# A change to a kernel

A Trainium2 kernel in raw Bass. Each change is traced through the code before it is run; then its result is given, and at the end why.

## The inputs

From the reference program:

~~~python
kernel_name = 'mk_conv_attn_hybrid_d2_conv_nchw256_r2_608108'
~~~

The reference program's inputs, by name, type and shape:

~~~text
x: float32 [8, 128, 32, 32]
L0_conv_wq: float32 [16, 128]
L0_conv_bq: float32 [16]
L0_conv_wk: float32 [16, 128]
L0_conv_bk: float32 [16]
L0_conv_wv: float32 [128, 128]
L0_conv_bv: float32 [128]
L1_attn_g_in_w: float32 [384, 128]
L1_attn_g_in_b: float32 [384]
L1_attn_g_out_w: float32 [128, 128]
L1_attn_g_out_b: float32 [128]
L1_attn_t_in_w: float32 [384, 128]
L1_attn_t_in_b: float32 [384]
L1_attn_t_out_w: float32 [128, 128]
L1_attn_t_out_b: float32 [128]
L1_attn_fus_w1: float32 [256, 256]
L1_attn_fus_b1: float32 [256]
L1_attn_fus_w2: float32 [128, 256]
L1_attn_fus_b2: float32 [128]
L1_attn_ffn_w1: float32 [256, 128]
L1_attn_ffn_b1: float32 [256]
L1_attn_ffn_w2: float32 [128, 256]
L1_attn_ffn_b2: float32 [128]
L1_attn_gn_g: float32 [128]
L1_attn_gn_b: float32 [128]
L1_attn_fn_g: float32 [128]
L1_attn_fn_b: float32 [128]
L1_ffn_gate_w: float32 [128, 8]
L1_ffn_gate_b: float32 [8]
L1_ffn_w1: float32 [8, 128, 512]
L1_ffn_b1: float32 [8, 512]
L1_ffn_w2: float32 [8, 512, 128]
L1_ffn_b2: float32 [8, 128]
~~~

## The kernel

This version passes the check below. Parts that the changes do not touch are left out, as marked.

~~~python
from contextlib import ExitStack
import numpy as np
import concourse.bass as bass
from concourse import mybir
F32 = mybir.dt.float32
BF16 = mybir.dt.bfloat16
U32 = mybir.dt.uint32
ALU = mybir.AluOpType
ACT = mybir.ActivationFunctionType
AX = mybir.AxisListType
P = 128
B = 8
N = 1024
C = 128
NT = N // P
HT = NT // 2
HN = N // 2
D = 16
HEADS = C // D
# ... lines 20 to 32 left out
KROWS = TERMS * D
# ... lines 34 to 37 left out
CAP = (5 * B * N) // (4 * E)
CT = CAP // P
FF = 512
FC = FF // P
# ... lines 42 to 46 left out
ONEHOT_STEP = 6
ROUTE_STEPS = 23
NORM_STEPS = 5
# ... lines 50 to 76 stand in the diff
    [("o_tokens", q, h) for q in range(QUADS) for h in range(2)]
    + [("o_channels", w, h) for w in range(2) for h in range(2)]
    + [u for h in range(2) for u in [("fuse1", 0, h), ("fuse1", 1, h), ("fuse2", h)]]
# ... lines 80 to 82 left out
TAIL_TURN = {u: n for n, u in enumerate(TAIL_USES)}
TAIL_COUNT = (B - 1) * (len(TAIL_USES) + 2) + 2
# ... lines 85 to 87 left out
END_TURN = {u: n for n, u in enumerate(END_USES)}
# ... lines 89 to 91 left out
PARTS = {
    "score_tile": [("pe", 0.22, 0.22), ("act", 0.54, 0.1)],
    "pv_group": [("pe", 1.0, 0.25)],
    "weights": [("sp", 3.0, 15.0), ("pe", 8.0, 0.2), ("dve", 8.0, 0.2), ("act", 0.1, 0.2)],
# ... lines 96 to 99 left out
    "load_x": [("sp", 0.4, 9.0)],
    "x_tokens": [("pe", 0.5, 0.3), ("act", 0.55, 0.1)],
    "conv_qk": [("pe", 0.9, 0.3), ("act", 1.25, 0.1)],
    "split": [("dve", 1.3, 0.2), ("act", 1.0, 0.2)],
    "split_low0": [("dve", 1.3, 0.2), ("sp", 0.4, 4.5)],
    "split_low": [("dve", 1.3, 0.2), ("sp", 1.3, 4.5)],
    "conv_stacks": [("sp", 5.5, 2.5)],
    "conv_v": [("pe", 0.87, 0.3), ("dve", 0.6, 0.1)],
    "conv_max": [("pe", 0.22, 0.22), ("dve", 0.6, 0.1)],
    "conv_guard": [("dve", 1.2, 0.1), ("pe", 0.1, 0.3), ("act", 0.3, 0.2), ("sp", 2.1, 2.5)],
    "conv_exp": [("pe", 0.22, 0.22), ("act", 0.54, 0.1)],
    "conv_pv": [("pe", 1.85, 0.25), ("dve", 0.5, 0.1)],
    "a_channels": [("pe", 0.45, 0.3), ("act", 0.54, 0.1)],
# ... lines 113 to 120 stand in the diff
    "recall": [("sp", 0.9, 8.5)],
    "bias": [("pool", 4.9, 0.2)],
    "local_dot": [("sp", 0.9, 6.0), ("pool", 3.6, 0.2)],
# ... lines 124 to 165 left out
EARLIER = {"head": 0.0, "maxima": 5.0, "scores": 0.0, "tail": 0.0, "local": 1.0}
# ... lines 167 to 173 left out
class Steps:
    def __init__(self):
        self.steps = []
        self.found = {}
        self.uses = {}
        self.keep_from = None
        self.keeps_on = False
    def add(self, chain, ahead, step, *before, banks=None, at=0.0):
        n = len(self.steps)
        deps = [(self.found[x], None) for x in before if x in self.found]
        held = None
        if banks:
            name, count = banks
            uses = self.uses.setdefault(name, [])
            if len(uses) >= count:
                held = uses[-count]
# ... lines 190 to 195 stand in the diff
        for n, (chain, ahead, step, deps, held, from_) in enumerate(self.steps):
            for k, (engine, time, arrives) in enumerate(PARTS[step[0]]):
                b = set()
                if k:
                    b.add(len(parts) - 1)
# ... lines 201 to 206 left out
                last_in[chain, engine] = len(parts)
                if engine == "pe":
                    part_of[n, "read"] = len(parts) + (1 if k + 1 < len(PARTS[step[0]]) else 0)
                part_of[n, "end"] = len(parts)
                parts.append((engine, time + BESIDES[engine], arrives, (ahead, step)))
                early.append(EARLIER.get(chain, 0.0))
                ready.append(from_)
                before.append(b)
        way = [0.0] * len(parts)
        for k in reversed(range(len(parts))):
            way[k] += parts[k][1] + parts[k][2]
            for b in before[k]:
                way[b] = max(way[b], way[k])
        done, free, orders = {}, {}, {}
        opens, left = [[] for _ in parts], [len(b) for b in before]
        for k, b in enumerate(before):
            for x in b:
                opens[x].append(k)
        todo = [k for k in range(len(parts)) if not left[k]]
        while todo:
            at = {}
            for k in todo:
                at[k] = max([free.get(parts[k][0], 0.0), ready[k]] + [done[b] for b in before[k]])
            first = min(at.values())
            k = min((k for k in at if at[k] <= first + TOGETHER), key=lambda k: (-way[k] - early[k], k))
            engine, time, arrives, step = parts[k]
            gap = at[k] - free.get(engine, 0.0)
            if engine == "pe" and self.keeps_on and step[1][0].startswith("end_") and gap > KEEP_OVER:
                orders[engine].append((step[0], ("end_keep_on", int(gap * KEEP_SHARE / KEEP_TAKES))))
# ... lines 236 to 238 left out
            orders.setdefault(engine, []).append(step)
            todo.remove(k)
            for x in opens[k]:
                left[x] -= 1
                if not left[x]:
                    todo.append(x)
# ... lines 245 to 265 stand in the diff
    s.add("head", a, ("stats_t", h), (a, ("conv_pv", HT * h + HT - 1)))
    s.add("head", a, ("norm_t", h), (a, ("stats_t", h)), (a - 1, ("keep",)))
def conv_half(s, a, h, ps=HEAD_PS):
    for j in range(NT):
        conv_exp(s, a, h, j, ps, (a, ("conv_pv", HT - 1)))
    for i in range(HT * h, HT * h + HT):
        conv_pv(s, a, i, ps)
    conv_norm(s, a, h)
def first_conv(s, a, ps):
    for use in FIRST_CONV:
        if use[0] == "conv_exp":
            conv_exp(s, a, use[1], use[2], ps)
        else:
            conv_pv(s, a, use[1], ps)
            if use[1] % HT == HT - 1:
                conv_norm(s, a, use[1] // HT)
def head_b(s, a, ps=HEAD_PS):
    s.add("head", a, ("keep",), (a, ("norm_t", 1)))
    for h in range(2):
# ... lines 285 to 295 stand in the diff
              (a, ("query_stacks", quad, t // (TILES // 2))), banks=MAX_PS)
    s.add("maxima", a, ("guard", quad), (a, ("max_tile", quad, TILES - 1)), banks=MAX_PS)
    s.add("maxima", a, ("guard_rows", quad), (a, ("guard", quad)),
          (a, ("guard_rows", 0)) if quad else (a - 1, ("guard_rows", 1)))
def scores(s, a, quad):
# ... lines 301 to 307 left out
    for n in range(TILES):
        s.add("scores", a, ("score_tile", quad, n), (a, ("guard_rows", quad)), (a, ("pv_group", quad, n // QH - 2)),
              banks=SCORE_PS)
# ... lines 311 to 313 left out
def local_attention(s, a):
    for g in range(NT // 2):
        s.add("local", a, ("local_dot", g), (a, ("local_out", g - 1)) if g else (a - 1, ("local_out", NT // 2 - 1)),
              (a, ("local_qkv", NT - 2)), (a, ("local_qkv", NT - 1)))
# ... lines 318 to 320 left out
def tail_a(s, a):
    for q in range(QUADS):
        for h in range(2):
            s.add("tail", a, ("o_tokens", q, h), (a, ("o_copy", q, h)), banks=TAIL_PS)
    s.add("tail", a, ("recall",), (a, ("keep",)), (a - 1, ("store_t2",)))
    for w in range(2):
        for h in range(2):
            s.add("tail", a, ("o_channels", w, h), (a, ("o_tokens", 1, 1)),
                  *([(a, ("local_out", NT // 2 - 1))] if w else []), banks=TAIL_PS)
# ... lines 330 to 365 left out
def values(s, a):
    for h in range(2):
        s.add("tail", a, ("global_v", h), (a, ("a_channels", 1)), (a - 1, ("pv_group", 1, GROUPS - 1)), banks=TAIL_PS)
def end_of_half(s, a, h):
    chain, ps = f"end{h}", (f"end{h}", 2)
    def add(name, *args, ps=None, before=()):
        s.add(chain, a, ("end_" + name, h, *args), *before, banks=ps)
# ... lines 373 to 399 left out
def all_steps():
    s = Steps()
    s.add("x", 0, ("load_x",))
    s.add("x", 0, ("weights",))
    head_a(s, 0, EARLY_PS)
    s.add("x", 1, ("load_x",), (0, ("conv_v", 1)))
    first_conv(s, 0, EARLY_PS)
    head_b(s, 0, EARLY_PS)
    stacks(s, 0, 0)
    stacks(s, 0, 1)
    values(s, 0)
    head_a(s, 1, EARLY_PS)
    conv_half(s, 1, 0, EARLY_PS)
    maxima(s, 0, 0)
    for a in range(B):
        if a + 2 < B:
            s.add("x", a + 2, ("load_x",), (a + 1, ("conv_v", 1)))
        if a:
            tail_a(s, a - 1)
            tail_b(s, a - 1)
        local_attention(s, a)
        maxima(s, a, 1)
        if a + 1 < B:
            conv_half(s, a + 1, 1)
            head_b(s, a + 1)
        scores(s, a, 0)
        scores(s, a, 1)
        if a + 1 < B:
            stacks(s, a + 1, 0)
            maxima(s, a + 1, 0)
            stacks(s, a + 1, 1)
            values(s, a + 1)
        if a + 2 < B:
            head_a(s, a + 2)
            conv_half(s, a + 2, 0)
    s.add("tail", B - 1, ("recall",), (B - 1, ("keep",)), (B - 2, ("store_t2",)))
    s.add("tail", B - 1, ("bias",), (B - 1, ("recall",)))
# ... lines 437 to 443 stand in the diff
    x_b = x.rearrange("b c h w -> b c (h w)")
    out_b = out.rearrange("b c h w -> b c (h w)")
    parts_d = nc.dram_tensor("parts_d", [B, 3, 2 * D, N], BF16).ap()
    gparts_d = nc.dram_tensor("gparts_d", [B, 2, HEADS, 3, D, N], BF16).ap()
    kv_d = nc.dram_tensor("kv_d", [B, N + 2 * PAD, 2 * C], F32)
    kv_a = kv_d.ap()
    ql_d = nc.dram_tensor("ql_d", [B, N, C], F32).ap()
    kept_d = nc.dram_tensor("kept_d", [B, 2, P, NT, C], F32).ap()
    t2_d = nc.dram_tensor("t2_d", [B * N, C], F32).ap()
    rows_d = nc.dram_tensor("rows_d", [E * CAP, ROW], F32).ap()
    ctx = ExitStack()
    with ctx:
        def sb(name, shape, dt=F32):
            return ctx.enter_context(nc.sbuf_tensor(name, shape, dt))
        def sem(name):
            return ctx.enter_context(nc.semaphore(name))
        bank = [ctx.enter_context(nc.psum_tensor(f"bank{i}", [P, HN], F32)) for i in range(8)]
        early_ps = [bank[k] for k in EARLY_BANKS]
# ... lines 462 to 475 left out
        cqkT = sb("cqkT", [P, 2 * D])
# ... lines 477 to 494 left out
        split_x = sb("split_x", [P, N])
        parts = sb("parts", [P, 3, N], BF16)
        cq_stack = sb("cq_stack", [P, N], BF16)
        ck_stack = sb("ck_stack", [P, N], BF16)
        cprob = sb("cprob", [P, NT, HN])
        cv_tok = sb("cv_tok", [P, NT, C + 1])
        t_tok = sb("t_tok", [P, NT, C])
        a_tok = sb("a_tok", [P, NT, C])
# ... lines 503 to 563 left out
        w1_e = [m[:, 0:FF] for m in (x_cm, split_x)]
        w2_e = [m[:, FF:2 * FF].rearrange("p (f c) -> p f c", c=C) for m in (x_cm, split_x)]
# ... lines 566 to 568 left out
        odd_e = hid[:, :, :].rearrange("p a b -> p (a b)")[:, 0:3 * HN].rearrange("p (k n) -> p k n", k=3).bitcast(U32)
# ... lines 570 to 572 left out
        end_tanh = [[cprob[:, 2 * h + m, :] for m in range(2)] for h in range(2)]
        end_half = [[cprob[:, 4 + 2 * h + m, :] for m in range(2)] for h in range(2)]
        end_grecip = [sb(f"end_grecip{h}", [P, HT, QH]) for h in range(2)]
        end_mv = [sb(f"end_mv{h}", [P, HT, 2]) for h in range(2)]
        nat = cprob[:, :, :].rearrange("p a b -> p (a b)")
        fin_tok = [m[:, HT * h:HT * h + HT, :] for m in (a_tok, t_old) for h in range(2)]
        fin_cm = [hid[:, k, h * HN:(h + 1) * HN] for k in range(2) for h in range(2)]
# ... lines 580 to 588 left out
        x_in = sem("x_in")
        kept = sem("kept")
        recalled = sem("recalled")
        head_full = sem("head_full")
        head_free = [sem(f"head_free{k}") for k in range(len(EARLY_BANKS))]
        split_step = sem("split_step")
        split_out = sem("split_out")
        gsplit_out = sem("gsplit_out")
        cstacks_in = sem("cstacks_in")
        cguard_step = sem("cguard_step")
        cguard_in = sem("cguard_in")
        cpv_made = sem("cpv_made")
        crecip_made = sem("crecip_made")
# ... lines 602 to 677 left out
        fin_made = [sem(f"fin_made{k}") for k in range(ENDS)]
        fin_out = [sem(f"fin_out{k}") for k in range(ENDS)]
        def after(eng, s, count):
# ... lines 681 to 693 stand in the diff
            return early_ps[k], head_full
        def head_filled(eng, b, use):
            after(eng, head_full, head_turn(b, use) + 1)
# ... lines 697 to 702 left out
            after(eng, head_free[k], n + 1)
        def key_slot(b, quad):
            return k_stack[(QUADS * b + quad) % KEY_SLOTS]
# ... lines 706 to 711 stand in the diff
            if isinstance(b, int) and b == 0 and h == 1:
                return prob[:, :, :, :].rearrange("p a b c -> p (a b) c")
            return cprob[:, :, :]
        def tail_done(eng, b, use):
            after(eng, tail_free, tail_count(b, use) + 1)
        def tail_count(b, use):
            if use[0] == "global_v":
                return (0 if isinstance(b, int) and b == 0 else (b - 1) * (TAIL_TURNS + 2) + 2) + use[1]
# ... lines 720 to 726 left out
        def end_read_once(eng, h, *use):
            n = END_TURN[use]
            eng.wait_ge(end_free[h][n % 2], sum(END_READERS[n % 2:n:2]) + 1)
# ... lines 730 to 736 stand in the diff
        BIAS_ROWS = ["conv", "gq", "gk", "go", "to", "fus0", "fus1", "ffn0", "ffn1"]
        COL = {n: i for i, n in enumerate(BIAS_ROWS)}
        NAT = [("cqk", None, 2 * D), ("cv", wv, P), ("bias", None, len(BIAS_ROWS))]
# ... lines 740 to 759 left out
        TARGET["bias"] = cols[:, 0:len(BIAS_ROWS)]
# ... lines 761 to 765 left out
        def _(sp):
            def n_at(i, rows_=P, first=0):
                return nat[first:first + rows_, i * C:(i + 1) * C]
# ... lines 769 to 792 left out
            loads += [(gn_cols[:, k:k + 1], v.rearrange("(c a) -> c a", a=1)) for k, v in enumerate((gn_g, gn_b))]
            assert len(loads) == WEIGHT_LOADS, len(loads)
            assert first_loads == FIRST_LOADS, first_loads
            sp.dma_start(x_cm[:, :], x_b[0]).then_inc(x_in, 16)
            for dst, src in loads[:FIRST_LOADS]:
                sp.dma_start(dst, src).then_inc(first_in, 16)
            def weights(b):
                for dst, src in loads[FIRST_LOADS:]:
                    sp.dma_start(dst, src).then_inc(weights_in, 16)
            def zero_scratch():
                sp.wait_ge(consts_made, 1)
                for n in range(B):
# ... lines 805 to 809 left out
            def load_x(b):
                if isinstance(b, int) and b == 0:
                    return
                head_filled(sp, b - 1, ("conv_v", 1))
                sp.dma_start(x_cm[:, :], x_b[b]).then_inc(x_in, 16)
            def keep(b):
                after(sp, a_made, (b + 1) * 2)
                sp.dma_start(kept_d[b, 0], t_tok[:, :, :]).then_inc(kept, 16)
                sp.dma_start(kept_d[b, 1], a_tok[:, :, :]).then_inc(kept, 16)
            def recall(b):
                after(sp, kept, (b + 1) * 32)
                sp.dma_start(t_old[:, :, :], kept_d[b, 0]).then_inc(recalled, 16)
                sp.dma_start(a_old[:, :, :], kept_d[b, 1]).then_inc(recalled, 16)
# ... lines 823 to 832 stand in the diff
                after(sp, split_out, b * 16 + 16)
                for r in range(TERMS):
                    sp.dma_start(cq_stack[D * r:D * r + D, :], parts_d[b, Q_PART[r], 0:D, :])\
                      .then_inc(cstacks_in, 16)
                    sp.dma_start(ck_stack[D * r:D * r + D, :], parts_d[b, K_PART[r], D:2 * D, :])\
                      .then_inc(cstacks_in, 16)
                if isinstance(b, int) and b == 0:
                    zero_scratch()
            def conv_guard(b):
                head_done(sp, b, ("conv_guard",))
# ... lines 843 to 845 left out
            def local_qkv(b, i):
                head_done(sp, b, ("local_qkv", i))
# ... lines 848 to 850 left out
            def stack_runs(b, w, st, quad, n, in_sem):
                src = gparts_d[b, w].rearrange("h s d n -> (s d) h n")
                for r, part, k in RUNS[w]:
                    sp.dma_start(st[D * r:D * (r + k), :, n],
                                 src[D * part:D * (part + k), quad * QH:(quad + 1) * QH, n]).then_inc(in_sem, 16)
            def query_stacks(b, quad, h):
                if b:
                    after(sp, score_full, (b - 1) * 2 * TILES + quad * TILES + TILES // 2 * (h + 1))
                after(sp, gsplit_out, b * 96 + 48)
                stack_runs(b, 0, q_stack[quad], quad, slice(h * HN, (h + 1) * HN), queries_in[quad][h])
            def key_stacks(b, quad):
                after(sp, score_full, (2 * b + quad - KEY_SLOTS + 1) * TILES)
                after(sp, gsplit_out, b * 96 + 96)
                stack_runs(b, 1, key_slot(b, quad), quad, slice(0, N), keys_in[quad])
            def guard_rows(b, quad):
                after(sp, max_free, b * 2 * (TILES + 1) + (quad + 1) * (TILES + 1))
                for s in range(3):
                    dst = q_stack[quad][KROWS + s:KROWS + s + 1, :, :].rearrange("a h (t p) -> a (h t) p", p=P)
                    sp.dma_start(dst, gneg_rows[s * QH * NT:(s + 1) * QH * NT, :]).then_inc(guard_in[quad], 16)
            def local_dot(b, g):
                if not (isinstance(b, int) and b == 0 and g == 0):
# ... lines 872 to 889 left out
            walk("sp", dict(end_store=end_store, load_x=load_x, weights=weights, keep=keep, recall=recall, split_low=split_low, split_low0=split_low0, conv_stacks=conv_stacks,
                          conv_guard=conv_guard, local_qkv=local_qkv, key_stacks=key_stacks, query_stacks=query_stacks,
# ... lines 892 to 911 left out
            sp.wait_ge(rows_out, B * NT * 16)
# ... lines 913 to 925 left out
        def _(pool):
# ... lines 927 to 971 left out
            def factors(st, m, scale, shift, stats_sem, free_sem, step_sem, made_sem, n, used):
# ... lines 973 to 990 left out
                tt(shift, m[:, 0, :], scale, ALU.mult).then_inc(made_sem, 1)
# ... lines 992 to 1020 left out
            def bias(b):
# ... lines 1022 to 1070 left out
            pool.wait_ge(t2_out, (B - 1) * 16)
            pool.wait_ge(end_t2_out, 2 * 16)
            for e in range(E):
                for i in range(CT):
                    if i * P % HN == 0:
                        pool.wait_ge(ey_made[i * P // HN], e + 1)
# ... lines 1077 to 1080 left out
        def _(pe):
# ... lines 1082 to 1094 left out
            def weights(b):
# ... lines 1096 to 1100 left out
                for k, w in enumerate("gt"):
                    mm(bank[6 + k][:, 0:2 * C], nat[:, WO[w] * C:(WO[w] + 1) * C], f1T[k], start=True, stop=True)\
                        .then_inc(weights_filled, 1)
                for m in range(2):
                    for k, name in enumerate(("go", "to")):
# ... lines 1106 to 1109 left out
            def x_tokens(b, h):
                ps, full = head_fill(pe, b, ("x_tokens", h))
                after(pe, x_in, (b + 1) * 16)
                for i in range(HT):
                    last = turn(ps[:, i * C:(i + 1) * C], x_cm[:, (HT * h + i) * P:(HT * h + i + 1) * P])
# ... lines 1115 to 1120 stand in the diff
                for i in range(HT):
                    last = mm(ps[:, i * C:(i + 1) * C], x_cm[:, (HT * h + i) * P:(HT * h + i + 1) * P], cvw[:, :],
                              start=True, stop=True)
                last.then_inc(full, 1)
            def conv_max(b, t):
                ps, full = head_fill(pe, b, ("conv_max", t))
# ... lines 1127 to 1129 left out
                mm(ps[:, :], cq_stack[0:KROWS, i * P:(i + 1) * P], ck_stack[0:KROWS, j * HN:(j + 1) * HN],
                   start=True, stop=True).then_inc(full, 1)
            def conv_guard(b):
                ps, full = head_fill(pe, b, ("conv_guard",))
                if isinstance(b, int) and b == 0:
# ... lines 1135 to 1138 left out
            def conv_exp(b, h, j):
                ps, full = head_fill(pe, b, ("conv_exp", h, j))
                if h == 0 and j == 0:
                    after(pe, cguard_in, (b + 1) * 48)
                mm(ps[:, :], ck_stack[0:KM, j * P:(j + 1) * P], cq_stack[0:KM, h * HN:(h + 1) * HN],
                   start=True, stop=True).then_inc(full, 1)
            def conv_pv(b, i):
                ps, full = head_fill(pe, b, ("conv_pv", i))
                if i % HT == 0:
                    head_done(pe, b, ("conv_exp", i // HT, NT - 1))
# ... lines 1149 to 1152 left out
            def a_channels(b, h):
# ... lines 1154 to 1158 left out
            def global_qk(b, w, h):
                ps, full = head_fill(pe, b, ("global_qk", w, h))
                head_done(pe, b, ("a_channels", h))
                mm(ps[:, :], gT[:, w, :], a_cm[:, h * HN:(h + 1) * HN], start=True, stop=True).then_inc(full, 1)
            def local_qkv(b, i):
# ... lines 1164 to 1180 left out
            def max_tile(b, quad, n):
# ... lines 1182 to 1187 left out
                mm(max_ps[max_bank(n)][:, :], q_stack[quad][0:KROWS, h, i * P:(i + 1) * P],
                   key_slot(b, quad)[0:KROWS, h, j * HN:(j + 1) * HN], start=True, stop=True).then_inc(max_full, 1)
# ... lines 1190 to 1194 left out
            def score_tile(b, quad, n):
# ... lines 1196 to 1204 left out
                mm(score_ps[n % 2][:, :], key_slot(b, quad)[0:KM, h, j * P:(j + 1) * P],
                   q_stack[quad][0:KM, h, half * HN:(half + 1) * HN], start=True, stop=True).then_inc(score_full, 1)
# ... lines 1207 to 1281 left out
            def end_fill(h, *use):
# ... lines 1283 to 1287 left out
                else:
                    pe.wait_ge(max_free, B * 2 * (TILES + 1))
# ... lines 1290 to 1362 left out
            walk("pe", dict(end_keep_on=end_keep_on, end_o_tokens=end_o_tokens, end_o_channels=end_o_channels, end_fuse1=end_fuse1,
                          end_fuse2=end_fuse2, end_x1_channels=end_x1_channels, end_ffn1=end_ffn1, end_ffn2=end_ffn2,
                          end_n2_channels=end_n2_channels, end_logits=end_logits, end_ranks=end_ranks, weights=weights, x_tokens=x_tokens, conv_qk=conv_qk, conv_v=conv_v, conv_max=conv_max,
                          conv_guard=conv_guard, conv_exp=conv_exp, conv_pv=conv_pv, a_channels=a_channels,
                          global_qk=global_qk, local_qkv=local_qkv, global_v=global_v, max_tile=max_tile,
# ... lines 1368 to 1414 left out
            with pe.Fori(0, 2 * B // ENDS) as r:
# ... lines 1416 to 1422 left out
        def _(act):
            def to(dst, src, **kw):
                return nc.scalar.activation(dst, src, ACT.Identity if kw else ACT.Copy, **kw)
            act.wait_ge(ident_made, 2)
            to(warm[:, :], ident[:, 0:1])
            act.wait_ge(weights_used, FIRST)
            def weights(b):
                act.wait_ge(weights_used, len(NAT) + 5)
            def x_tokens(b, h):
                ps, free = head_read(act, b, ("x_tokens", h))
                if h == 0 and not (isinstance(b, int) and b == 0):
                    after(act, kept, b * 32)
                to(t_tok[:, HT * h:HT * h + HT, :], ps[:, :].rearrange("p (t c) -> p t c", c=C))\
# ... lines 1436 to 1448 stand in the diff
            def global_qk(b, w, h):
                if w == 0:
                    split_load(b, ("global_qk", w, h), 1, h, C, hcols[:, 0:1], 0.25)
                else:
                    split_load(b, ("global_qk", w, h), 2, h, C, cols[:, COL["gk"]:COL["gk"] + 1], 1.0)
            def conv_guard(b):
                ps, free = head_read(act, b, ("conv_guard",))
                after(act, cguard_in, b * 48)
                to(cneg_rows[:, :], ps[:, :].bitcast(BF16)[0:3 * NT, 0:P]).then_inc(free, 1)
            def conv_exp(b, h, j):
# ... lines 1459 to 1464 stand in the diff
                if h == 0 and not (isinstance(b, int) and b == 0):
                    tail_done(act, b - 1, ("global_v", 1))
                to(a_cm[:, h * HN:(h + 1) * HN], ps[:, :]).then_inc(free, 1)
# ... lines 1468 to 1474 stand in the diff
                return last
            def half(h):
                return slice(HT * h, HT * h + HT)
            def norm_t(b, h):
                if h == 0:
                    after(act, kept, b * 32)
                after(act, norm_rstd, b * 2 + h + 1)
                normalise(a_tok[:, half(h), :], t_tok[:, half(h), :], rstd, shift).then_inc(a_made, 1)
# ... lines 1483 to 1489 left out
            def norm_t2(b, h):
                if h == 0 and not (isinstance(b, int) and b == 0):
                    after(act, rows_out, b * NT * 16)
                tail_normalise(b, 4 + h, x1[:, half(h), :], rows[:, half(h), :])
            def score_tile(b, quad, n):
                after(act, score_full, b * 2 * TILES + quad * TILES + n + 1)
                g, h = n // QH, n % QH
                if h == 0 and not (isinstance(b, int) and b == 0 and quad == 0 and g < 2):
                    after(act, pv_made, b * 2 * GROUPS + quad * GROUPS + g - 1)
                nc.scalar.activation(prob[:, g % 2, h, :], score_ps[n % 2][:, :], ACT.Exp).then_inc(exp_made, 1)
            def o_copy(b, quad, h):
                after(act, pv_made, b * 2 * GROUPS + quad * GROUPS + (h + 1) * NT)
                if not (isinstance(b, int) and b == 0):
                    tail_done(act, b - 1, ("o_tokens", quad, h))
                to(o_raw[:, quad, h, :], o_ps[:, :]).then_inc(o_copied, 1)
            def local_max(b, g):
                after(act, local_step, b * 28 + 7 * g + 4)
                nc.scalar.activation(ls[:, :, :, :], ls[:, :, :, :], ACT.Exp, scale=float(1.0 / np.sqrt(LD)))\
# ... lines 1508 to 1510 left out
            def o_channels(b, w, h):
                tail_wait(b, ("o_channels", w, h))
                to(y_cm[:, w, h * HN:(h + 1) * HN], tail_ps[:, :]).then_inc(tail_free, 1)
            def silu(b, use, count, bias):
# ... lines 1515 to 1518 left out
                to(half_t[:, :], tail_ps[:, :], bias=bias, scale=0.5).then_inc(tail_free, 1)
# ... lines 1520 to 1527 left out
            def n2_channels(b, h):
                tail_wait(b, ("n2_channels", h))
                to(y_cm[:, 1, h * HN:(h + 1) * HN], tail_ps[:, :]).then_inc(tail_free, 1)
# ... lines 1531 to 1533 left out
            def end_o_channels(b, h, w):
                ps, free = end_filled(act, h, "o_channels", w)
                tail_done(act, b - 1, ("logits",) if w else ("ffn1", 1, 1))
                to(y_cm[:, w, h * HN:(h + 1) * HN], ps[:, :]).then_inc(free, 1)
            def end_tanh_of(h, use, m, bias):
                ps, free = end_filled(act, h, use, m)
                nc.scalar.activation(end_tanh[h][m], ps[:, :], ACT.Tanh, bias=bias, scale=0.5).then_inc(free, 1)
# ... lines 1541 to 1550 left out
            def end_n2_channels(b, h):
                ps, free = end_filled(act, h, "n2_channels")
                to(y_cm[:, 1, h * HN:(h + 1) * HN], ps[:, :]).then_inc(free, 1)
# ... lines 1554 to 1557 left out
            walk("act", dict(end_o_channels=end_o_channels, end_fuse1=end_fuse1, end_x1_channels=end_x1_channels,
                           end_ffn1=end_ffn1, end_n2_channels=end_n2_channels, end_ranks=end_ranks, weights=weights, split=split, norm_t=norm_t, norm_u=norm_u, norm_v=norm_v, norm_t2=norm_t2,
                           x_tokens=x_tokens, conv_qk=conv_qk, conv_guard=conv_guard, conv_exp=conv_exp,
                           a_channels=a_channels, global_qk=global_qk, score_tile=score_tile, o_copy=o_copy,
                           local_max=local_max, o_channels=o_channels, fuse1=fuse1, x1_channels=x1_channels, ffn1=ffn1,
                           n2_channels=n2_channels, ranks=ranks))
            def expert_columns(e):
                if e:
                    act.wait_ge(eh_full, e * FC * 3)
                for c, (lo, n) in enumerate(XT_CHUNKS):
                    act.wait_ge(ext_full, e * 3 + c + 1)
                    to(x_e[:, lo:lo + n], bank[c % 2][:, 0:n]).then_inc(ext_free, 1)
            def expert_hidden(e):
                for f in range(FC):
                    for c, (lo, n) in enumerate(XT_CHUNKS):
# ... lines 1573 to 1576 left out
                        nc.scalar.activation(hid_e[f][:, lo:lo + n], bank[2 + u % 4][:, 0:n], ACT.Relu,
                                             bias=b1c[:, e * FC + f:e * FC + f + 1]).then_inc(eh_free, 1)
# ... lines 1579 to 1583 left out
            with act.Fori(0, 2 * B // ENDS) as r:
                for k in range(ENDS):
                    act.wait_ge(fin_full[k], r + 1)
                    act.wait_ge(fin_out[k], r * 16)
                    to(fin_cm[k], bank[k][:, :]).then_inc(fin_made[k], 1)
                    act.wait_ge(fin_made[k], r + 1)
                    act.dma_start(out_b[r * (ENDS // 2) + k // 2, :, k % 2 * HN:(k % 2 + 1) * HN], fin_cm[k])\
                       .then_inc(fin_out[k], 16)
            for k in range(ENDS):
                act.wait_ge(fin_out[k], 2 * B // ENDS * 16)
        @block.vector
        def _(dve):
# ... lines 1596 to 1602 left out
            def weights(b):
# ... lines 1604 to 1606 left out
                for k, w in enumerate((fgT, flT)):
# ... lines 1608 to 1618 left out
                v.tensor_scalar(hcols[:, 1:3], hcols[:, 5:7], 0.5, None, ALU.mult).then_inc(weights_used, 1)
            def split(b, w):
                r = slice(0, 2 * D if w == 0 else C)
# ... lines 1622 to 1632 stand in the diff
                ps, free = head_read(dve, b, ("conv_v", h))
                v.tensor_tensor(cv_tok[:, HT * h:HT * h + HT, 0:C], ps[:, :].rearrange("p (t c) -> p t c", c=C),
                                bc[:, BC["bv"], None, :].to_broadcast([P, HT, C]), ALU.add)\
                    .then_inc(free, 1)
            def conv_max(b, t):
                ps, free = head_read(dve, b, ("conv_max", t))
                v.tensor_reduce(cmax[:, t // 2, t % 2:t % 2 + 1], ps[:, :], AX.X, ALU.max)\
                    .then_inc(free, 1)
            def neg_parts(maxima, neg, rest, parts_, step, n):
                v.tensor_reduce(neg, maxima, AX.X, ALU.max, negate=True).then_inc(step, 1)
                after(dve, step, n + 1)
                v.tensor_copy(parts_[:, 0, :], neg).then_inc(step, 1)
                after(dve, step, n + 2)
                v.tensor_tensor(rest, neg, parts_[:, 0, :], ALU.subtract).then_inc(step, 1)
                after(dve, step, n + 3)
                v.tensor_copy(parts_[:, 1, :], rest).then_inc(step, 1)
                after(dve, step, n + 4)
                v.tensor_tensor(rest, rest, parts_[:, 1, :], ALU.subtract).then_inc(step, 1)
                after(dve, step, n + 5)
                v.tensor_copy(parts_[:, 2, :], rest).then_inc(step, 1)
            def conv_guard(b):
                head_done(dve, b, ("conv_max", 2 * NT - 1))
                if isinstance(b, int) and b == 0:
                    dve.wait_ge(consts_made, 2)
                neg_parts(cmax[:, :, :], cneg[:, :], crest[:, :], cneg_parts, cguard_step, b * 6)
            def conv_pv(b, i):
                ps, free = head_read(dve, b, ("conv_pv", i))
                v.reciprocal(crecip[:, i:i + 1], ps[:, C:C + 1]).then_inc(crecip_made, 1)
                after(dve, crecip_made, b * NT + i + 1)
                if i == 0:
                    head_done(dve, b, ("x_tokens", 1))
# ... lines 1664 to 1673 left out
            def local_qkv(b, i):
# ... lines 1675 to 1680 left out
            def global_v(b, h):
# ... lines 1682 to 1684 left out
                v.tensor_tensor(v_tok[:, HT * h:HT * h + HT, :, 0:D],
                                tail_ps[:, :].rearrange("p (t h d) -> p t h d", h=HEADS, d=D),
                                bc[:, BC["gv"], :].rearrange("p (h d) -> p h d", d=D)[:, None, :, :]
                                .to_broadcast([P, HT, HEADS, D]), ALU.add).then_inc(tail_free, 1)
# ... lines 1689 to 1708 left out
            def o_tokens(b, quad, h):
# ... lines 1710 to 1712 left out
                v.reciprocal(grecip[:, :, :], ps[:, :, :, D]).then_inc(grecip_made, 1)
# ... lines 1714 to 1717 left out
            def local_max(b, g):
# ... lines 1719 to 1730 left out
                v.tensor_tensor(ls[:, :, :, :], ls[:, :, :, :], lmx[:, :, None, :].to_broadcast([P, 2, WIN, LH]),
                                ALU.subtract).then_inc(local_step, 1)
# ... lines 1733 to 1828 left out
            def end_o_tokens(b, h, quad):
                ps, free = end_filled(dve, h, "o_tokens", quad)
                ps = ps[:, :].rearrange("p (t h c) -> p t h c", h=QH, c=CG)
                v.reciprocal(end_grecip[h][:, :, :], ps[:, :, :, D]).then_inc(end_recip[h], 1)
                dve.wait_ge(end_recip[h], quad + 1)
                v.tensor_tensor(og_tok[:, HT * h:HT * h + HT, quad, :, :], ps[:, :, :, 0:D],
                                end_grecip[h][:, :, :, None].to_broadcast([P, HT, QH, D]), ALU.mult).then_inc(free, 1)
            def end_silu(h, use, m, bias, n):
# ... lines 1837 to 1841 left out
                v.tensor_scalar(end_half[h][m], ps[:, :], 0.5, bias, ALU.mult, ALU.add).then_inc(free, 1)
# ... lines 1843 to 2008 left out
~~~

## The check

Each version is built for the chip and then run in the instruction-level simulator with its race detector on. The run must end, and the outputs must be finite and agree with the reference within bounds. A version can fail by a data race, a semaphore race, a deadlock, NaN or inf, wrong values, a read of memory that it has not written, or a refusal by the build. The simulator fills memory that was never written with NaN and refuses most reads of bytes that still belong to an earlier tile. The race detector takes semaphore waits and drains, with what follows from them, as order. Queue order serves between TensorE's matmuls and transposes, except in the row-tile case below; on another engine it does not order a compute instruction's write after an earlier compute instruction's read, whatever the distance. It also counts as data races, when nothing orders them, two engines on one PSUM bank and 32-partition quadrant, reads included; two matmuls from different row tiles of one tiling mode into one bank and quadrant; and two Pool instructions in which different Q7 cores both read or both write the same 16 partitions, the cores being counted from each operand's start partition. A wait on an engine's compute instruction covers its earlier compute instructions. Most reads of SBUF or PSUM bytes last written under another tensor's name are refused, padding included.

## Change 1, to the kernel above

~~~diff
--- before.py
+++ after.py
@@ -50,27 +50,10 @@
 SCRATCH_LOADS = 2 * B + E * CT // NT
 XT_CHUNKS = [(0, 512), (512, 512), (1024, 256)]
 MASKED = -1.0e30
-LOCAL_AFTER = [range(0, 2), range(2, NT)]
-HEAD_USES = (
-    [("conv_qk", h) for h in range(2)] + [("x_tokens", h) for h in range(2)]
-    + [("conv_v", h) for h in range(2)] + [("conv_max", t) for t in range(2 * NT)] + [("conv_guard",)]
-    + [u for h in range(2) for u in
-       [("conv_exp", h, j) for j in range(NT)] + [("conv_pv", i) for i in range(HT * h, HT * h + HT)]]
-    + [("a_channels", h) for h in range(2)]
-    + [u for w in range(2) for u in
-       [("global_qk", w, h) for h in range(2)] + [("local_qkv", i) for i in LOCAL_AFTER[w]]]
-)
-HEAD_TURN = {u: n for n, u in enumerate(HEAD_USES)}
-HEAD_TURNS = len(HEAD_USES)
 FIRST_CONV = ([("conv_exp", 0, j) for j in range(NT)]
               + [u for i in range(HT) for u in (("conv_exp", 1, 2 * i), ("conv_exp", 1, 2 * i + 1), ("conv_pv", i))]
               + [("conv_pv", i) for i in range(HT, NT)])
-FIRST_HEAD_TURN = dict(HEAD_TURN)
-FIRST_HEAD_TURN.update({u: HEAD_TURN["conv_exp", 0, 0] + n for n, u in enumerate(FIRST_CONV)})
-assert sorted(FIRST_HEAD_TURN.values()) == list(range(HEAD_TURNS))
 EARLY_BANKS = [0, 4, 5]
-EARLY_USES = HEAD_TURNS + HEAD_TURN["conv_pv", HT - 1] + 1
-EARLY_ON = [len(range(k, EARLY_USES, len(EARLY_BANKS))) for k in range(len(EARLY_BANKS))]
 ENDS = 4
 MAX_BANKS = 3
 TAIL_USES = (
@@ -113,8 +96,8 @@
     "keep": [("sp", 1.0, 4.0)],
     "global_qk": [("pe", 0.88, 0.3), ("act", 1.2, 0.1)],
     "local_qkv": [("pe", 0.65, 0.3), ("dve", 0.5, 0.2), ("sp", 0.9, 2.5)],
-    "key_stacks": [("sp", 1.4, 8.0)],
-    "query_stacks": [("sp", 1.4, 6.0)],
+    "key_stacks": [("sp", 1.4, 5.2)],
+    "query_stacks": [("sp", 1.4, 3.2)],
     "global_v": [("pe", 0.88, 0.3), ("dve", 0.6, 0.1)],
     "o_tokens": [("pe", 0.46, 0.3), ("dve", 0.65, 0.1)],
     "o_channels": [("pe", 0.45, 0.3), ("act", 0.54, 0.1)],
@@ -190,6 +173,8 @@
             uses.append(n)
         self.steps.append((chain, ahead, step, deps, held, at))
         self.found[ahead, step] = n
+    def turns(self, banks):
+        return {(self.steps[n][1], self.steps[n][2]): k for k, n in enumerate(self.uses[banks])}
     def plan(self):
         parts, before = [], []
         part_of, last_in, early, ready = {}, {}, [], []
@@ -245,21 +230,30 @@
         return orders
 HEAD_PS, EARLY_PS = ("head", 1), ("head", len(EARLY_BANKS))
 TAIL_PS, MAX_PS, SCORE_PS = ("tail", 1), ("max", 3), ("score", 2)
+def split_of(s, a, w, low, after):
+    s.add("split", a, ("split", w), (a, after))
+    s.add("split", a, low, (a, ("split", w)))
 def head_a(s, a, ps=HEAD_PS):
     for h in range(2):
-        s.add("head", a, ("conv_qk", h), (a, ("load_x",)), (a - 1, ("split_low", 2)), banks=ps)
-    s.add("head", a, ("split", 0), (a, ("conv_qk", 1)))
-    s.add("head", a, ("split_low0",), (a, ("split", 0)))
-    s.add("head", a, ("conv_stacks",), (a, ("split_low0",)))
+        s.add("head", a, ("conv_qk", h), (a, ("load_x",)), (a - 1, ("keep",)), banks=ps)
+    split_of(s, a, 0, ("split_low0",), ("conv_qk", 1))
+    s.add("split", a, ("conv_stacks",), (a, ("split_low0",)), (a - 1, ("conv_exp", 1, NT - 1)))
     for h in range(2):
         s.add("head", a, ("x_tokens", h), (a, ("load_x",)), (a - 1, ("keep",)), banks=ps)
     for h in range(2):
         s.add("head", a, ("conv_v", h), banks=ps)
+    if a:
+        local_rows(s, a - 1, ps)
     for t in range(2 * NT):
         s.add("head", a, ("conv_max", t), (a, ("conv_stacks",)), banks=ps)
     s.add("head", a, ("conv_guard",), (a, ("conv_max", 2 * NT - 1)), banks=ps)
+def local_rows(s, a, ps):
+    for i in range(NT):
+        s.add("head", a, ("local_qkv", i), (a, ("a_channels", 1)),
+              (a, ("local_qkv", i - 2)) if i >= 2 else (a - 1, ("local_qkv", i + NT - 2)), banks=ps)
 def conv_exp(s, a, h, j, ps, *before):
-    s.add("head", a, ("conv_exp", h, j), (a, ("conv_guard",)), (a, ("weights",)), *before, banks=ps)
+    s.add("head", a, ("conv_exp", h, j), (a, ("conv_guard",)), (a, ("weights",)), (a - 1, ("split_low", 1)),
+          *before, banks=ps)
 def conv_pv(s, a, i, ps):
     s.add("head", a, ("conv_pv", i), (a, ("conv_exp", i // HT, NT - 1)), banks=ps)
 def conv_norm(s, a, h):
@@ -285,11 +279,11 @@
         s.add("head", a, ("a_channels", h), (a, ("norm_t", h)), (a - 1, ("global_v", 1)), banks=ps)
     for w in range(2):
         for h in range(2):
-            s.add("head", a, ("global_qk", w, h), (a, ("a_channels", h)), (a, ("split_low", 1) if w else ("split_low0",)), banks=ps)
-        s.add("head", a, ("split", 1 + w), (a, ("global_qk", w, 1)))
-        s.add("head", a, ("split_low", 1 + w), (a, ("split", 1 + w)))
-        for i in LOCAL_AFTER[w]:
-            s.add("head", a, ("local_qkv", i), (a, ("a_channels", 1)), (a, ("local_qkv", i - 2)), banks=ps)
+            s.add("head", a, ("global_qk", w, h), (a, ("a_channels", h)),
+                  *([(a - 1, ("split_low", 2)), (a, ("split_low0",))] if w else []), banks=ps)
+        split_of(s, a, 1 + w, ("split_low", 1 + w), ("global_qk", w, 1))
+    if a == B - 1:
+        local_rows(s, a, ps)
 def maxima(s, a, quad):
     for t in range(TILES):
         s.add("maxima", a, ("max_tile", quad, t), (a, ("key_stacks", quad)),
@@ -437,7 +431,7 @@
     for h in range(2):
         end_of_half(s, B - 1, h)
     s.keep_from = (B - 1, ("pv_group", 1, GROUPS - 1))
-    return s.plan()
+    return s.plan(), s.turns("head")
 def hybrid_kernel(nc, x, wq, bq, wk, bk, wv, bv, g_in_w, g_in_b, g_out_w, g_out_b, t_in_w, t_in_b, t_out_w,
                   t_out_b, fus_w1, fus_b1, fus_w2, fus_b2, ffn_w1, ffn_b1, ffn_w2, ffn_b2, gn_g, gn_b, fn_g,
                   fn_b, gate_w, gate_b, w1, b1, w2, b2, out):
@@ -681,13 +675,12 @@
             if not isinstance(count, int) or count > 0:
                 eng.wait_ge(s, count)
         def head_turn(b, use):
-            first = isinstance(b, int) and b == 0
-            return b * HEAD_TURNS + (FIRST_HEAD_TURN if first else HEAD_TURN)[use]
+            return head_turns[b, use]
         def head_seat(b, use):
             n = head_turn(b, use)
-            if isinstance(n, int) and n < EARLY_USES:
+            if n < EARLY_USES:
                 return n % len(EARLY_BANKS), n // len(EARLY_BANKS)
-            return 0, b * HEAD_TURNS + (HEAD_TURN[use] - sum(EARLY_ON[1:]))
+            return 0, n - sum(EARLY_ON[1:])
         def head_fill(pe, b, use):
             k, n = head_seat(b, use)
             after(pe, head_free[k], n)
@@ -706,6 +699,14 @@
         def max_at(n):
             half, m = n // (TILES // 2), n % (TILES // 2)
             return m // NT, HT * half + m % NT // 2, m % 2
+        flat = cprob[:, :, :].rearrange("p a b -> p (a b)")
+        def split_home(b, w):
+            if w == 1:
+                return flat[:, 0:3 * HN].bitcast(BF16).rearrange("p (s n) -> p s n", s=3), flat[:, 3 * HN:5 * HN]
+            if w == 0 and b:
+                return (flat[:, 5 * HN:8 * HN].bitcast(BF16).rearrange("p (s n) -> p s n", s=3),
+                        a_tok[:, :, :].rearrange("p t c -> p (t c)"))
+            return parts[:, :, :], split_x[:, :]
         def part_at(w, s):
             return 2 - s if w == 2 else s
         def conv_prob(b, h):
@@ -730,7 +731,9 @@
         def end_done(eng, h, *use):
             n = END_TURN[use]
             eng.wait_ge(end_free[h][n % 2], sum(END_READERS[n % 2:n + 1:2]))
-        orders = all_steps()
+        orders, head_turns = all_steps()
+        EARLY_USES = head_turns[1, ("conv_pv", HT - 1)] + 1
+        EARLY_ON = [len(range(k, EARLY_USES, len(EARLY_BANKS))) for k in range(len(EARLY_BANKS))]
         def walk(name_, steps):
             for b, (name, *args) in orders[name_]:
                 steps[name](b, *args)
@@ -823,10 +826,10 @@
             def split_low(b, w):
                 after(sp, split_step, b * 9 + 3 * w + 3)
                 for s in range(3):
-                    sp.dma_start(gparts_d[b, w - 1, :, s], parts[:, s, :]).then_inc(gsplit_out, 16)
+                    sp.dma_start(gparts_d[b, w - 1, :, s], split_home(b, w)[0][:, s, :]).then_inc(gsplit_out, 16)
             def split_low0(b):
                 after(sp, split_step, b * 9 + 3)
-                sp.dma_start(parts_d[b].rearrange("s c n -> c s n"), parts[0:2 * D, :, :]).then_inc(split_out, 16)
+                sp.dma_start(parts_d[b].rearrange("s c n -> c s n"), split_home(b, 0)[0][0:2 * D]).then_inc(split_out, 16)
             def conv_stacks(b):
                 if not (isinstance(b, int) and b == 0):
                     head_filled(sp, b - 1, ("conv_exp", 1, NT - 1))
@@ -1115,6 +1118,7 @@
                 last.then_inc(full, 1)
             def conv_qk(b, h):
                 ps, full = head_fill(pe, b, ("conv_qk", h))
+                after(pe, x_in, (b + 1) * 16)
                 mm(ps[0:2 * D, :], cqkT[:, :], x_cm[:, h * HN:(h + 1) * HN], start=True, stop=True).then_inc(full, 1)
             def conv_v(b, h):
                 ps, full = head_fill(pe, b, ("conv_v", h))
@@ -1436,13 +1440,15 @@
                     .then_inc(free, 1)
             def split_load(b, use, w, h, rows_, bias, scale):
                 ps, free = head_read(act, b, use)
-                if h == 0:
-                    if w:
-                        after(act, split_out, b * 16 + 16)
-                    after(act, gsplit_out, b * 96 + 48 * max(w - 1, 0))
+                if h == 0 and w == 0:
+                    after(act, kept, b * 32)
+                if h == 0 and w == 2:
+                    after(act, split_out, 16)
+                    after(act, gsplit_out, b * 96)
                 n = slice(h * HN, (h + 1) * HN)
-                to(parts[0:rows_, part_at(w, 0), n], ps[0:rows_, :], bias=bias, scale=scale)
-                to(split_x[0:rows_, n], ps[0:rows_, :], bias=bias, scale=scale)\
+                parts_, rest = split_home(b, w)
+                to(parts_[0:rows_, part_at(w, 0), n], ps[0:rows_, :], bias=bias, scale=scale)
+                to(rest[0:rows_, n], ps[0:rows_, :], bias=bias, scale=scale)\
                     .then_inc(free, 1)
             def conv_qk(b, h):
                 split_load(b, ("conv_qk", h), 0, h, 2 * D, cols[0:2 * D, COL["conv"]:COL["conv"] + 1], 1.0)
@@ -1459,6 +1465,8 @@
                 ps, free = head_read(act, b, ("conv_exp", h, j))
                 if j == 0 and not (isinstance(b, int) and b == 0):
                     head_filled(act, b - 1 if h == 0 else b, ("conv_pv", NT - 1 if h == 0 else HT - 1))
+                    if h == 0:
+                        after(act, gsplit_out, (b - 1) * 96 + 48)
                 nc.scalar.activation(conv_prob(b, h)[:, j, :], ps[:, :], ACT.Exp).then_inc(free, 1)
             def a_channels(b, h):
                 ps, free = head_read(act, b, ("a_channels", h))
@@ -1468,7 +1476,8 @@
             def split(b, w):
                 r = slice(0, 2 * D if w == 0 else C)
                 after(act, split_step, b * 9 + 3 * w + 1)
-                to(parts[r, part_at(w, 1), :], split_x[r, :]).then_inc(split_step, 1)
+                parts_, rest = split_home(b, w)
+                to(parts_[r, part_at(w, 1), :], rest[r, :]).then_inc(split_step, 1)
             def normalise(dst, src, scale, shift_):
                 for i in range(HT):
                     last = to(dst[:, i, 0:C], src[:, i, :], scale=scale[:, i:i + 1], bias=shift_[:, i:i + 1])
@@ -1622,11 +1631,14 @@
                 uses = [("conv_qk",), ("global_qk", 0), ("global_qk", 1)][w]
                 head_done(dve, b, (*uses, 1))
                 n = b * 9 + 3 * w
-                v.tensor_tensor(split_x[r, :], split_x[r, :], parts[r, part_at(w, 0), :], ALU.subtract).then_inc(split_step, 1)
+                parts_, rest = split_home(b, w)
+                v.tensor_tensor(rest[r, :], rest[r, :], parts_[r, part_at(w, 0), :], ALU.subtract).then_inc(split_step, 1)
             def split_low(b, w):
                 r = slice(0, 2 * D if w == 0 else C)
                 after(dve, split_step, b * 9 + 3 * w + 2)
-                v.tensor_tensor(parts[r, part_at(w, 2), :], split_x[r, :], parts[r, part_at(w, 1), :], ALU.subtract).then_inc(split_step, 1)
+                parts_, rest = split_home(b, w)
+                v.tensor_tensor(parts_[r, part_at(w, 2), :], rest[r, :], parts_[r, part_at(w, 1), :], ALU.subtract)\
+                    .then_inc(split_step, 1)
             def split_low0(b):
                 split_low(b, 0)
             def conv_v(b, h):
~~~

### Trace

1. The diff, hunk by hunk.
- Removed: `HEAD_USES`, `HEAD_TURN`, `FIRST_HEAD_TURN`, and module-level `EARLY_USES` and `EARLY_ON`.
- `PARTS`: planned arrival of `key_stacks` and `query_stacks` shortened.
- `turns()`: maps (b, use) to its place in `uses["head"]`.
- `head_a`, `head_b`: the splits move to a chain "split"; `local_qkv` of b-1 moves after `conv_v` of b; dependencies change.
- `head_turn`, `head_seat`: now read the dictionary; bank 0, 4, 5 seats.
- `split_home`: w=1 lives in `cprob`; w=0 with b>=1 in `cprob` and `a_tok`; otherwise `parts` and `split_x`.
- SP `split_low` and `split_low0` read the homes; PE `conv_qk` gains an `x_in` wait.
- ACT `split_load`: waits on `kept`, `split_out`, `gsplit_out` change; ACT `conv_exp` gains a `gsplit_out` wait; ACT and DVE splits use the homes.

2. Shapes of the homes. `cprob` is 8 x 512 = 4096 fp32 per partition. The w=1 parts take columns 0:1536, which bitcast to 3072 bf16 = 3 x 1024, and its rest takes 1536:2560. The w=0 parts take 2560:4096, and its rest is `a_tok`, 8 x 128 = 1024. The regions are disjoint and keep their tensors' names. ACT and DVE access SBUF with legal dtypes, and each `to(parts_...)` and `to(rest...)` writes before the DVE subtract, which does `head_done(...)`. This closes.

3. Head turns. For b=0, `conv_qk` 0 and 1 take turns 0 and 1, banks 0 and 4; `x_tokens` 0 takes turn 2, bank 5. `EARLY_USES = head_turns[1, ("conv_pv", HT - 1)] + 1` is the end of `conv_half(s, 1, 0, EARLY_PS)`, the last step given `EARLY_PS`. The next use is n = EARLY_USES, giving seat n - sum(EARLY_ON[1:]) = EARLY_ON[0], exactly the count bank 0 has received. Do PE, ACT and DVE follow this order? Every bank use of "head" is in chain "head". The chain-order lines 201 to 206 are left out, but `last_in[chain, engine]` tracks the last part for that chain and engine. The counting agrees.

4. Does `conv_qk(b)` overwrite `cprob` or `a_tok` while they are in use? For b=1 onward its turn follows `conv_pv(b-1, 7)` and `a_channels(b-1, 1)`, so ACT's `head_read` comes after PE read `cprob` and `a_tok`. `after(act, kept, b * 32)` covers both keep DMAs of b-1 (32 at b=1, 224 at b=7). The later `conv_exp(b, 0, j)` writes columns 2560:4096 behind `conv_stacks`, which waited `split_out, b * 16 + 16`. This closes on those lines.

5. `split_step` rises by 9 per b: DVE +1, ACT +1, DVE +1 for each w. DVE `split(b, 1)` comes after `split_low0(b)` in one chain, so values 1..9 at b=0, 10..18 at b=1 and 64..72 at b=7 each have one incrementing instruction. No fault.

6. `parts` and `split_x` at w=2. For b=0 the earlier tenant is w=0, and `after(act, split_out, 16)` covers it. For b>=1 it is w=2 of b-1, and `after(act, gsplit_out, b * 96)` asks for 96, 192, ... 672. At a middle trip b=3 could DMAs of (3, w=1) help reach 288? `key_stacks(b-1)` on SP waits for the same b*96, and `stacks(s, a + 1, ...)` stands in the plan ahead of the next head_b. This one is probably ordered.

7. Lost waits. The old `split_load` had `after(act, gsplit_out, b * 96 + 48 * max(w - 1, 0))`, which at w=2 meant b*96+48: ACT did not fill for w=2 until the three w=1 stores had landed. That also kept SP's `split_low(b, 2)` from being issued before them, since it waits on `split_step, b * 9 + 9`. The old plan likewise had `("split_low", 1) if w`. Both are gone. What now keeps the w=2 stores behind the w=1 stores?

8. At b=0 the w=1 branch is `split_low`: three `dma_start` with +16 each, 48 in all, from `cprob`. At w=2 ACT waits only `split_out` >= 16 and `gsplit_out` >= 0, which `after` skips. DVE `split(0, 2)`, ACT `split`, DVE `split_low` then bring `split_step` to 9, and SP issues three more +16. No line between waits for `gsplit_out` 48. Six DMAs can be in flight on one semaphore.

9. Who waits at the middle value? `query_stacks`: `after(sp, gsplit_out, b * 96 + 48)`, then it reads `gparts_d[b, 0]`. With six stores in flight, 48 can be reached by the sixteenths of w=1 and w=2 mixed. The Trainium skill, on DMA, says two DMAs in flight that share a semaphore can fill each other's count, and that completion is not first-in first-out per issuing engine. So 48 does not show that the w=1 stores landed.

10. Does SP order save it by putting `query_stacks` before `split_low(b, 2)`? By the plan's figures, after DVE's `split_low(0, 1)` the SP part starts 0.2 later, takes 1.3 and arrives 4.5 later, near 6.0. Meanwhile `split(0, 2)` costs 1.3+0.2 and 1.0+0.2, and `split_low` 1.3+0.2, so SP can start the w=2 stores near 4.2, before queries are ready near 6.0. BESIDES is left out but small shifts do not reverse this easily. For b>=1 `query_stacks` also waits on `score_full` of b-1, later still. The w=2 stores thus tend to go first.

11. Could `key_stacks(b, quad)`, waiting b*96+96, stand before every query on SP? Its data arrives near 4.2+1.3+4.5 = 10, later than the queries' 6.0. The body of `stacks` is left out, so a forced order is not excluded, but nothing printed gives one.

12. The new ACT line `after(act, gsplit_out, (b - 1) * 96 + 48)` has the same middle value: 48 at b=1, 624 at b=7. It guards `cprob` columns 0:2560 against the w=1 stores. Any safety again comes from an earlier SP wait for the full 96 reaching ACT through `conv_guard`. It probably holds late in the run, yet is no protection on its own.

13. Local rows. `local_qkv(a-1)` now runs before `a_channels(a)` on PE, so `a_cm` still holds a-1; `local_rows` at B-1 is added in `head_b`. `conv_qk` has its own `x_in` wait. Both close.

14. Weighing. Geometry, turns and the `cprob` and `a_tok` reuse hold. The weak point is `gsplit_out`: the removed 48 wait let two groups of increments overlap, while `query_stacks` still waits at the midpoint. A semaphore race is the forecast, a DRAM data race the sibling outcome; the hidden order in `stacks` is the main chance of a pass.

Verdict before the run: it fails with a semaphore race (chance of passing: 36 in 100).

### Result

The version failed with a semaphore race.

~~~text
SemaphoreRace: SP (I-164) waits for semaphore $118 gsplit_out >= 48, which can be met by SP (I-156) (incremented it to 16), SP (I-157) (incremented it to 32), SP (I-158) (incremented it to 48) and also by SP (I-160) (incremented it to 64), SP (I-161) (incremented it to 80), SP (I-162) (incremented it to 96): on hardware the wait may pass after either.
~~~

## Trying a fix

Step 9 found this fault: I-164 is the wait of `query_stacks` for 48 at b=0, I-156 to I-158 the w=1 stores, I-160 to I-162 the w=2 stores. A repair must order each group of stores after the previous group's landing; `split_low` on SP issues them all.

~~~diff
--- before.py
+++ after.py
@@ -826,4 +826,5 @@
             def split_low(b, w):
                 after(sp, split_step, b * 9 + 3 * w + 3)
+                after(sp, gsplit_out, b * 96 + 48 * (w - 1))
                 for s in range(3):
                     sp.dma_start(gparts_d[b, w - 1, :, s], split_home(b, w)[0][:, s, :]).then_inc(gsplit_out, 16)
~~~

Each group of three stores is now issued only after all earlier groups have landed, so no wait for 48 or for a multiple of 96 can count a later group. The wait names only stores that SP likely issued earlier, through the one chain "split", so a deadlock is unlikely. The separate homes stay. The main risk is a second fault in the new order of steps or in the reuse of `cprob`, which the first message hid. Chance of passing: 77 in 100.

The patched version passed the check.

The pass confirms that spacing the stores ends the race; the patched version was not run on a chip. The patch cures the fault but adds more order than needed: SP stands at each group until the earlier ones have landed, so w=1 and w=2 stores no longer overlap, and its later steps wait too. The try's "A repair must order each group of stores after the previous group's landing" is too strict: with a semaphore for each w, the w=2 stores could not count towards the wait of `query_stacks`. The w=1 wait for `b * 96` was not tested alone. "Likely issued earlier" rests on left-out lines.

## Why change 1 failed

In the passing kernel ACT waited `gsplit_out >= b * 96 + 48` at w = 2 before filling `parts`. SP's second group waits for `split_step` at `b * 9 + 9`, which follows that fill, so the buffer wait also kept the semaphore's groups apart.

The deciding rule stands in the message and in the Trainium skill's DMA page: DMAs in flight that share a semaphore can fill each other's count. A chip could thus let `query_stacks` read stale `gparts_d`; not run.

The trace in hindsight. Steps 7 to 10 decided it. The message confirms step 10's issue order at b = 0 and settles step 11's doubt: no forced order saved this wait.

Step 12 is false in "guards `cprob` columns 0:2560 against the w=1 stores": the stores read the parts, columns 0:1536; 1536:2560 is the rest, which no store reads.

Step 8's "ACT waits only" omits the `head_read` call, which comes first.

The first message does not settle step 6's "probably". In the patched version SP waits for `b * 96` before the w=1 stores of b, so they cannot help ACT's wait reach that count. Step 12's midpoint wait stands unchanged, and is now safe because SP issues the w=2 stores only after the w=1 stores have landed.

To carry over. When a change gives a DMA source its own buffer and drops the reuse wait, check whether that wait also kept two DMA groups on one semaphore apart while a reader waits for the first group's count.
